# A change to a kernel

A Trainium2 kernel in Tile for eight cores. Each change is traced through the code before it is run; then its result is given, and at the end why.

## The inputs

From the reference program:

~~~python
kernel_name = 'mk_prb_d1_jaxref_r8_29ecdc'
_drawn_inputs = setup_float32
def setup_float32(seed: int=0):
    np.random.seed(seed)
    _w = jnp.asarray
    def _L0_attn_setup():
        import jax, jax.numpy as jnp
        import numpy as np
        B, T, C, H = (2, 256, 128, 16)
        D = C // H
        def _alibi_slopes(n_heads):
            return 2.0 ** (-(8.0 / n_heads) * jnp.arange(1, n_heads + 1, dtype=jnp.float32))
        key = jax.random.key(0)
        k1, k2, k3 = jax.random.split(key, 3)
        return {'x': jax.random.normal(k1, (B, T, C), dtype=jnp.float32), 'w_attn': jax.random.normal(k2, (C, 3 * C), dtype=jnp.float32) * 0.02, 'b_attn': jnp.zeros((3 * C,), dtype=jnp.float32), 'w_proj': jax.random.normal(k3, (C, C), dtype=jnp.float32) * 0.02, 'b_proj': jnp.zeros((C,), dtype=jnp.float32)}
    _L0_attn_in = _L0_attn_setup()
    def _L0_ffn_setup():
        import jax, jax.numpy as jnp
        import numpy as np
        E, H, I = (8, 128, 512)
        B, S = (4, 256)
        key = jax.random.key(0)
        k0, k1, k2, k3 = jax.random.split(key, 4)
        s = 0.02
        return {'hidden_states': jax.random.normal(k0, (B, S, H), dtype=jnp.float32), 'w1': jax.random.normal(k1, (E, H, I), dtype=jnp.float32) * s, 'b1': jnp.zeros((E, I), dtype=jnp.float32), 'w2': jax.random.normal(k2, (E, I, H), dtype=jnp.float32) * s, 'b2': jnp.zeros((E, H), dtype=jnp.float32), 'wr': jax.random.normal(k3, (H, E), dtype=jnp.float32) * s, 'br': jnp.zeros((E,), dtype=jnp.float32)}
    _L0_ffn_in = _L0_ffn_setup()
    _d = {'L0_attn_x': _L0_attn_in['x'], 'L0_attn_w_attn': _L0_attn_in['w_attn'], 'L0_attn_b_attn': _L0_attn_in['b_attn'], 'L0_attn_w_proj': _L0_attn_in['w_proj'], 'L0_attn_b_proj': _L0_attn_in['b_proj'], 'L0_ffn_w1': _L0_ffn_in['w1'], 'L0_ffn_b1': _L0_ffn_in['b1'], 'L0_ffn_w2': _L0_ffn_in['w2'], 'L0_ffn_b2': _L0_ffn_in['b2'], 'L0_ffn_wr': _L0_ffn_in['wr'], 'L0_ffn_br': _L0_ffn_in['br']}
    _x0 = _d['L0_attn_x']
    _d['L0_attn_x'] = jax.random.normal(jax.random.fold_in(jax.random.key(0), 1), (8, 512, 128), dtype=_x0.dtype)
    del _x0
    return _d
def setup_float32(seed=0):
    import zlib
    import numpy as np
    out = dict(_drawn_inputs(seed))
    spreads = {'L0_attn_b_attn': (0.0, 0.382),
     'L0_attn_b_proj': (0.0, 0.1),
     'L0_ffn_b1': (0.0, 0.631),
     'L0_ffn_b2': (0.0, 0.1),
     'L0_ffn_br': (0.0, 0.1)}
    factors = {'L0_attn_w_attn': 3.866}
    for name, (base, spread) in spreads.items():
        noise = np.random.default_rng([zlib.crc32(name.encode()), seed]).standard_normal(out[name].shape)
        drawn = base * np.exp(spread * noise) if base else spread * noise
        out[name] = jnp.asarray(drawn.astype(out[name].dtype))
    for name, factor in factors.items():
        out[name] = (out[name] * factor).astype(out[name].dtype)
    return out
def setup_inputs():
    return {k: jnp.asarray(v).astype(jnp.bfloat16) for k, v in setup_float32(0).items()}
~~~

## The kernel

This version passes the check below. Parts that the changes do not touch are left out, as marked.

~~~python
import ml_dtypes
import numpy as np
import concourse.bass as bass
from concourse import mybir
from concourse.replica_groups import (
    PhysicalAddress,
    get_dma_mask_from_physical,
    logical_to_physical_core_id,
)
BF = mybir.dt.bfloat16
F16 = mybir.dt.float16
F32 = mybir.dt.float32
I32 = mybir.dt.int32
U32 = mybir.dt.uint32
AF = mybir.ActivationFunctionType
OP = mybir.AluOpType
AX = mybir.AxisListType
ET = mybir.EngineType
T, C, H, D = 512, 128, 16, 8
E, I = 8, 512
W = 64
ND = 7
NW = E + ND
S = NW * W
SC = float(1.0 / np.sqrt(8.0))
NF = 34
BIG = 1024.0
def input_shard_spec():
    return {"L0_attn_x": (("core_a", "core_b", "hbm"), None, None)}
def _bf(a):
    return np.asarray(a, dtype=np.float32).astype(ml_dtypes.bfloat16)
def _consts():
    p = np.arange(128)
    cb = np.zeros((128, 528), np.float32)
    cb[:, 400:528] = -32768.0 * (p[:, None] > p[None, :])
    cb[:, 0:128] = np.eye(128)
    cb[:, 128:256] = p[:, None] < p[None, :]
    cb[:, 256:384] = 1.0
    for h in range(H):
        lim = 71.0 - 32.0 * 2.0 ** (-(8.0 / H) * (h + 1))
        cb[8 * h : 8 * h + 8, 384 + h] = SC / lim
    cf = np.zeros((128, 148), np.float32)
    cf[:, 80:144] = (np.arange(8)[None, :] <= np.arange(8)[:, None]).reshape(1, 64)
    cf[:, 144] = p % 32
    cf[:, 0:8] = p[:, None] + 128 * np.arange(8)[None, :]
    cf[:, 8:16] = np.arange(8)[None, :]
    cf[:, 16:24] = 64 * np.arange(8)[None, :]
    cf[:, 24:80] = np.tile(64.0 * (1 + np.arange(7)), 8)[None, :]
    pos = np.arange(T)
    r = np.arange(1, 16)
    feat = np.zeros((NF, T + 2), np.float32)
    feat[0, 0:T] = 1.0
    feat[1, 0:T] = pos - pos % 2
    feat[2, 0:T] = pos % 2
    feat[3:18, 0:T] = pos[None, :] // 32 == r[:, None]
    feat[18:33, 0:T] = -BIG * (pos[None, :] // 32 < r[:, None])
    feat[33, 0:T] = 1.0
    feat[0, T] = 1.0
    feat[33, T + 1] = 1.0
    aug = np.zeros((NF - 1, 2, 4, 4, 32), np.float32)
    for h in range(H):
        g, j = divmod(h, 4)
        s = 2.0 ** (-(8.0 / H) * (h + 1)) * np.sqrt(8.0)
        s1 = float(_bf(s))
# ... lines 65 to 74 left out
            aug[3 + i, 1, g, j, 15 + i] = 1.0
            aug[18 + i, 0, g, j, 15 + i] = 1.0
    es = np.zeros((40, 512), np.float32)
    for e in range(8):
        es[e, 64 * e : 64 * e + 64] = 1.0
        es[32 + e, 64 * e : 64 * e + 64] = 1.0
    ft = np.einsum("rap,rt->pat", aug[1:, :, 0].reshape(NF - 2, 2, 128), feat[1 : NF - 1, 0:T])
    band = np.where(np.arange(896)[None, :] <= p[:, None] + 384, 0.0, -1e30)
    return _bf(band), _bf(cb), cf, _bf(feat), _bf(aug.reshape(NF - 1, 1024)), _bf(es), _bf(ft)
def kernel(tc, ins, outs):
    nc = tc.nc
    x = ins["L0_attn_x"]
    out = outs[0]
    band_n, cb_n, cf_n, feat_n, aug_n, es_n, ft_n = _consts()
    band_d = nc.inline_tensor(band_n, name="c_band")
    cb_d = nc.inline_tensor(cb_n, name="c_bf")
    cf_d = nc.inline_tensor(cf_n, name="c_f32")
    feat_d = nc.inline_tensor(feat_n, name="c_feat")
    aug_d = nc.inline_tensor(aug_n, name="c_aug")
    es_d = nc.inline_tensor(es_n, name="c_es")
    ft_d = nc.inline_tensor(ft_n.reshape(128, 1024), name="c_ft")
    mult, add, sub = OP.mult, OP.add, OP.subtract
    tri_of = lambda c: c[:, 80:144].rearrange("p (e i) -> p e i", i=8)
    area = -(-nc._sbuf_addr_for_side("left") // 32) * 32
    with (
        nc.sbuf_tensor("mine_area", [128, 512], BF),
        tc.sbuf_pool(name="sb", bufs=1) as sb,
        tc.sbuf_pool(name="pp", bufs=8) as pp,
        tc.psum_pool(name="ps", bufs=1) as ps,
        tc.manual_schedule(engines={ET.PE, ET.Activation, ET.DVE}),
    ):
        def t(shape, dt, name):
            return sb.tile(shape, dt, name=name)
        def misc(shape, dt, name):
            return ps.tile(shape, dt, name=name, tag="misc", bufs=2)
        nc.scalar.preload_act_table_set("natural_log_exp_and_others")
        xs = t([128, 4, 128], BF, "xs")
        nc.sync.dma_start(
            out=xs[:].rearrange("p (h k) c -> p h k c", k=2),
            in_=x[0].rearrange("(h p k) c -> p h k c", h=2, k=2),
        )
        cb = t([128, 528], BF, "cb")
        nc.scalar.dma_start(out=cb[:], in_=cb_d[:, :])
        wa = t([128, 384], BF, "wa")
        nc.sync.dma_start(out=wa[:], in_=ins["L0_attn_w_attn"][:, :])
        wr = t([128, 8], BF, "wr")
        nc.sync.dma_start(out=wr[:], in_=ins["L0_ffn_wr"][:, :])
        ident, ustr, ones = cb[:, 0:128], cb[:, 128:256], cb[:, 256:384]
        lim = cb[:, 384:400]
        ntri = cb[:, 400:528]
        wu = t([128, 512], BF, "wu")
        nc.vector.memset(wu[:].bitcast(U32), 0)
# ... lines 127 to 135 left out
        )
        ba = ins["L0_attn_b_attn"]
        nc.sync.dma_start(
            out=augl[NF - 1 : NF, :, :, :, 0:8].rearrange("r a g j d -> r (a g j) d"),
            in_=ba[0:256].rearrange("(r n d) -> r n d", r=1, d=8),
        )
        wqk = t([128, 2, 4, 4, 32], BF, "wqk")
        nc.gpsimd.memset(wqk[:].rearrange("p a g j d -> p (a g j d)").bitcast(U32), 0)
        nc.gpsimd.tensor_copy(
            out=wqk[:, :, :, :, 0:8].rearrange("p a g j d -> p (a g j) d"),
            in_=wa[:, 0:256].rearrange("p (n d) -> p n d", d=8),
# ... lines 147 to 149 left out
        v = t([128, 4, 16, 32], BF, "v")
        nc.gpsimd.memset(v[:].rearrange("p k h d -> p (k h d)").bitcast(U32), 0)
        nc.gpsimd.memset(v[:].rearrange("p k h d -> p (k h) d")[:, :, 8:9], 1.0)
        cf = t([128, 148], F32, "cf")
        nc.sync.dma_start(out=cf[:], in_=cf_d[:, :])
# ... lines 155 to 158 left out
        brb = t([128, 8], BF, "brb")
        nc.gpsimd.dma_start(out=brb[:], in_=ins["L0_ffn_br"][:].partition_broadcast(128))
        bvb = t([128, 16, 8], BF, "bvb")
        nc.gpsimd.dma_start(
            out=bvb[:].rearrange("p h d -> p (h d)"), in_=ba[256:384].partition_broadcast(128)
        )
        wp = t([128, 128], BF, "wp")
        nc.sync.dma_start(out=wp[:], in_=ins["L0_attn_w_proj"][:, :])
        w1s = t([128, 8, 512], BF, "w1s")
        w2s = t([128, 8, 4, 128], BF, "w2s")
        nc.sync.dma_start(out=w1s[:], in_=ins["L0_ffn_w1"].rearrange("e h i -> h e i"))
        nc.sync.dma_start(
            out=w2s[:], in_=ins["L0_ffn_w2"].rearrange("e (p k) c -> p e k c", k=4)
        )
        e8 = t([128, S], BF, "e8")
        nc.gpsimd.memset(e8[:, 0:512].bitcast(U32), 0)
        nc.gpsimd.dma_start(out=e8[0:40, 0:512], in_=es_d[:, :])
        b1s = t([128, 512], BF, "b1s")
        nc.gpsimd.memset(b1s[:].bitcast(U32), 0)
        for r in (0, 32):
            nc.gpsimd.dma_start(out=b1s[r : r + 8, :], in_=ins["L0_ffn_b1"][:, :])
        b2 = ins["L0_ffn_b2"]
        b2w = t([128, 8, 128], BF, "b2w")
        for h in range(2):
            nc.gpsimd.dma_start(
                out=b2w[64 * h : 64 * h + 64, 0:4, :],
                in_=b2[h::2, :].partition_broadcast(64),
            )
        bpb = t([128, 128], BF, "bpb")
        nc.gpsimd.dma_start(out=bpb[:], in_=ins["L0_attn_b_proj"][:].partition_broadcast(128))
        iot = t([128, S], F16, "iot")
        nc.gpsimd.iota(
            iot[:], pattern=[[1, S]], base=0, channel_multiplier=0,
            allow_small_or_imprecise_dtypes=True,
        )
        ones16 = t([128, 128], F16, "ones16")
        nc.gpsimd.memset(ones16[:], 1.0)
        id16 = t([128, 128], F16, "id16")
        nc.gpsimd.tensor_copy(out=id16[:], in_=ident)
        xb = t([128, 4, 128], F32, "xb")
        every = t([128, 8, 512], BF, "every")
        nc.gpsimd.memset(every[:].rearrange("p r f -> p (r f)").bitcast(U32), 0)
        st = t([128, 4, 6], F32, "st")
        mv = t([128, 4, 2], F32, "mv")
# ... lines 203 to 208 left out
        def warm(n, tag="misc"):
            wu_ps = ps.tile([128, 512], F32, name="wu_ps", tag=tag, bufs=2)
            for i in range(n):
                nc.tensor.matmul(
                    wu_ps[:], lhsT=wu[:, 0:128], rhs=wu[:], start=True, stop=True
                )
        def aug_mm(dst, a, g):
            nc.tensor.matmul(
                dst, lhsT=augl[:, a, g].rearrange("r j d -> r (j d)"), rhs=feat[:, 0:T],
                start=True, stop=False,
            )
        def w_mm(dst, a, g, rhs, start):
            nc.tensor.matmul(
                dst, lhsT=wqk[:, a, g].rearrange("p j d -> p (j d)"), rhs=rhs,
                start=start, stop=True,
            )
# ... lines 225 to 231 left out
        def route_logits():
# ... lines 233 to 241 left out
            nc.vector.tensor_tensor(
                out=lg[:], in0=l1[:], in1=brb[:].unsqueeze(1).to_broadcast(bc8), op=add
            )
        def route_max():
            for k in range(4):
                nc.vector.max(out=m8[:, k, :], in_=lg[:, k, :])
            for k in range(4):
                nc.vector.max_index(out=ix[:, k, :], in_max=m8[:, k, :], in_values=lg[:, k, :])
        def route_mask():
            ef = t([128, 4], F32, "ef")
            nc.vector.tensor_copy(out=ef[:], in_=ix[:, :, 0])
            gt = t([128, 4], F32, "gt")
            nc.vector.tensor_tensor(out=gt[:], in0=m8[:, :, 1], in1=m8[:, :, 0], op=sub)
            nc.vector.tensor_tensor(
                out=msk[:], in0=io8.unsqueeze(1).to_broadcast(bc8),
                in1=ef[:].unsqueeze(2).to_broadcast(bc8), op=OP.is_equal,
            )
            nc.scalar.activation(out=ge[:], in_=gt[:], func=AF.Exp)
        def gates():
            nc.vector.tensor_scalar(out=ge[:], in0=ge[:], scalar1=1.0, scalar2=None, op0=add)
            nc.vector.reciprocal(out=gate[:], in_=ge[:])
        babs = t([128, 2], F32, "babs")
        limb = t([128, 16], F32, "limb")
        def bias_bound():
            nc.vector.tensor_reduce(
                out=babs[:], in_=bcol[:, 0:2].unsqueeze(2), axis=AX.X, op=OP.max,
                apply_absolute_value=True,
            )
            nc.vector.tensor_scalar(
                out=limb[:], in0=lim, scalar1=babs[:, 1:2], scalar2=None, op0=mult
            )
        warm(5, "y")
        xT_ps = misc([128, 512], BF, "xT_ps")
        for k in range(4):
            nc.tensor.transpose(xT_ps[:, k * 128 : k * 128 + 128], xs[:, k, :], ident)
# ... lines 277 to 280 left out
        warm(3, "y")
        rt_ps = misc([128, 5, 8], F32, "rt_ps")
        for k in range(4):
            nc.tensor.matmul(
# ... lines 285 to 288 left out
        pq0 = [ps.tile([128, 512], F32, name=f"pq0{a}", tag="sc", bufs=2) for a in range(2)]
# ... lines 290 to 293 left out
        for h in range(2):
            xnT_ps = ps.tile([128, 2, 128], BF, name="xnT_ps", tag="y" if h else "misc", bufs=2)
# ... lines 296 to 301 left out
            dst = xnT[:, 256 * h : 256 * h + 256].rearrange("p (a k) -> p a k", k=2)
            src = xnT_ps[:].rearrange("p k a -> p a k")
            if h == 0:
                nc.scalar.activation(out=dst, in_=src, func=AF.Copy)
            else:
                route_logits()
                bias_bound()
                nc.vector.tensor_copy(out=dst, in_=src)
        route_max()
        ck = [ps.tile([128, 512], F32, name=f"ck{a}", tag="y", bufs=2) for a in range(2)]
# ... lines 312 to 323 left out
        nc.vector.scalar_tensor_tensor(
            out=bnr[:], in0=lim, scalar=mx[1][:], in1=limb[:], op0=mult, op1=add
        )
        bnl = t([128, 1], BF, "bnl")
        nc.vector.tensor_tensor(out=bnl[:], in0=mx[0][:], in1=babs[:, 0:1], op=add)
        col_ps = misc([128, 2, 4, 2], F32, "col_ps")
        for i in range(2):
            for g in range(4):
# ... lines 332 to 345 left out
        def bound():
            bnd_ps = misc([128, 16], F32, "bnd_ps")
            nc.tensor.matmul(
                bnd_ps[:], lhsT=bnl[:].to_broadcast([128, 128]), rhs=bnr[:], start=True, stop=True
            )
            junk = t([128, 16], F32, "junk")
            nc.vector.tensor_scalar(
                out=junk[:], in0=bnd_ps[:], scalar1=1.0, scalar2=SC, op0=OP.is_le, op1=mult,
                accum_out=esc[:],
            )
# ... lines 356 to 359 left out
            nc.vector.tensor_scalar(
                out=xnS[:], in0=xnT[:], scalar1=safe[:], scalar2=None, op0=mult
            )
            nc.vector.scalar_tensor_tensor(
                out=col[:], in0=cols[:, 1], scalar=safe[:], in1=cols[:, 0], op0=mult, op1=add
            )
            nc.vector.tensor_scalar(
                out=flag[:], in0=safe[0:1, :], scalar1=-1.0, scalar2=1.0, op0=mult, op1=add
            )
        def values():
            vp = ps.tile([128, 4, 128], F32, name="vp", tag="y", bufs=2)
            for k in range(4):
                nc.tensor.matmul(
                    vp[:, k, :], lhsT=xnT[:, k * 128 : k * 128 + 128], rhs=wa[:, 256:384],
                    start=True, stop=True,
                )
            nc.vector.tensor_tensor(
                out=v[:, :, :, 0:8], in0=vp[:].rearrange("p k (h d) -> p k h d", d=8),
                in1=bvb[:].unsqueeze(1).to_broadcast([128, 4, 16, 8]), op=add,
            )
        def project(g, sides=(0, 1), tag="misc"):
            for a in sides:
                pq = ps.tile([128, 512], F32, name="pq", tag=tag, bufs=2)
                w_mm(pq[:], a, g, xnT[:] if a else xnS[:], True)
                nc.vector.scalar_tensor_tensor(
                    out=qk[:, g, a], in0=pq[:], scalar=col[:, g, a : a + 1], in1=ft[:, a],
                    op0=add, op1=add,
                )
        def proj_bias():
            nc.gpsimd.tensor_tensor(
                out=xb[:], in0=xs[:], in1=bpb[:].unsqueeze(1).to_broadcast([128, 4, 128]), op=add
            )
        dl = t([128, 8], F32, "dl")
# ... lines 393 to 398 left out
        def ranks():
            rk = ps.tile([128, 5, 8], F32, name="rk", tag="y", bufs=2)
            nc.tensor.matmul(
                rk[:, 0:4, :], lhsT=ustr, rhs=msk[:], start=True, stop=False, skip_group_check=True
            )
            for k in range(4):
                nc.tensor.matmul(
                    rk[:, k + 1 : 5, :], lhsT=ones,
                    rhs=msk[:, k : k + 1, :].to_broadcast([128, 4 - k, 8]),
                    start=False, stop=(k == 3), skip_group_check=True,
                )
            nc.vector.tensor_copy(out=rkt[:], in_=rk[:])
        def windows():
# ... lines 412 to 417 left out
            ext = t([128, 8], F32, "ext")
            nc.vector.tensor_reduce(out=ext[:], in_=cmp[:], axis=AX.X, op=add)
            cum = t([128, 8, 8], F32, "cum")
            nc.vector.tensor_tensor(
# ... lines 422 to 424 left out
            exe = t([128, 8], F32, "exe")
            nc.vector.tensor_tensor(out=exe[:], in0=ext[:], in1=io8, op=add)
            nc.vector.tensor_reduce(out=wend[:], in_=cum[:], axis=AX.X, op=add)
            rke = t(bc8, F32, "rke")
            nc.vector.tensor_tensor(
                out=rke[:], in0=rkt[:, 0:4, :], in1=e64.unsqueeze(1).to_broadcast(bc8), op=add
            )
            ew = t([128, 7, 8], F32, "ew")
# ... lines 433 to 436 left out
            nc.vector.scalar_tensor_tensor(
                out=dl[:], in0=wend[:], scalar=7.0, in1=exe[:], op0=add, op1=sub
            )
            nc.vector.tensor_reduce(out=ewr[:], in_=ew[:], axis=AX.X, op=add)
            sel = t(bc8, F32, "sel")
            nc.vector.scalar_tensor_tensor(
# ... lines 443 to 446 left out
            nc.vector.tensor_scalar(
                out=ewi[:], in0=ewr[:], scalar1=7.0, scalar2=None, op0=OP.min
            )
            nc.vector.scalar_tensor_tensor(
                out=sel[:], in0=sel[:], scalar=64.0, in1=rke[:], op0=mult, op1=add
            )
            nc.vector.tensor_tensor(out=sel[:], in0=sel[:], in1=msk[:], op=mult)
            nc.vector.tensor_reduce(out=slot[:], in_=sel[:], axis=AX.X, op=add)
            _, regs = nc.values_load_multi_w_load_instructions(
                ewi[0:1, :], engines=[ET.SP], min_val=0, max_val=7,
                skip_runtime_bounds_check_because="clamped to 0..7 above",
            )
            for w in range(ND):
                nc.sync.dma_start(
                    out=w1d[:, w, :],
                    in_=ins["L0_ffn_w1"][bass.ds(regs[w], 1), :, :].rearrange("e h i -> h (e i)"),
                )
                nc.sync.dma_start(
                    out=w2d[:, w, :],
                    in_=ins["L0_ffn_w2"][bass.ds(regs[w], 1), :, :].rearrange(
                        "e (p k) c -> p (e k c)", k=4
                    ),
# ... lines 469 to 476 left out
        def dyn_onehot():
            nc.vector.tensor_scalar(
                out=e8[:, 512:S].rearrange("e (w s) -> e w s", s=64),
                in0=ewr[:].unsqueeze(2).to_broadcast([128, 7, 64]),
                scalar1=cf[:, 144:145], scalar2=None, op0=OP.is_equal,
            )
        pm = t([128, 4, S], BF, "pm")
# ... lines 484 to 487 left out
        def gather_matrix(i):
            lo, hi = ((0, 512), (512, S))[i]
            for k in range(4):
                nc.vector.tensor_scalar(
                    out=pm[:, k, lo:hi], in0=iot[:, lo:hi], scalar1=slot[:, k : k + 1],
                    scalar2=None, op0=OP.is_equal,
                )
        parts = {}
        def gather(i, half, tag):
            lo, hi = ((0, 512), (512, S))[i]
            if half == 0:
                parts[i] = ps.tile([128, 512], F32, name="xg_ps", tag=tag, bufs=2)
            for k in (2 * half, 2 * half + 1):
                nc.tensor.matmul(
                    parts[i][:, 0 : hi - lo], lhsT=xn[:, k, :], rhs=pm[:, k, lo:hi],
                    start=(k == 0), stop=(k == 3),
                )
            if half:
                nc.vector.tensor_copy(out=xg[:, lo:hi], in_=parts[i][:, 0 : hi - lo])
        def slot_diag():
            for k in range(4):
                nc.vector.tensor_scalar(
                    out=dg[:, k, :], in0=id16[:], scalar1=slot[:, k : k + 1], scalar2=None, op0=mult
                )
        def slots_bc():
            sl_ps = misc([128, 512], F32, "sl_ps")
            nc.tensor.matmul(
                sl_ps[:], lhsT=ones16[:], rhs=dg[:].rearrange("p k c -> p (k c)"),
                start=True, stop=True,
            )
            nc.vector.tensor_copy(out=slb[:], in_=sl_ps[:])
        def scatter_matrix(js):
            for j in js:
                nc.vector.tensor_scalar(
                    out=ptm[:, j, :], in0=slb[:], scalar1=iop[:, j : j + 1], scalar2=None,
                    op0=OP.is_equal,
                )
        hs = t([128, NW, 4, 64], BF, "hs")
        y2 = t([128, 8, 128], BF, "y2")
        nc.gpsimd.memset(y2[64:128, 7, :], 0.0)
        def w1c(w, k):
            src = w1s[:, w, :] if w < E else w1d[:, w - E, :]
            return src[:, k::4]
        def w2c(w, k):
            return w2s[:, w, k, :] if w < E else w2d[:, w - E, k * 128 : k * 128 + 128]
        def up(h_ps, w0, nw):
            for k, r in ((0, 0), (2, 32), (1, 0), (3, 32)):
# ... lines 535 to 547 left out
        def act(h_ps, w0, nw):
            nc.scalar.activation(
                out=hs[:, w0 : w0 + nw].rearrange("p w k s -> p k w s"),
                in_=h_ps[:, :, 0:nw, :], func=AF.Gelu,
            )
        def down(w0, nw, tag):
            y2p = ps.tile([128, 2, 128], F32, name="y2p", tag=tag, bufs=2)
            for w in range(w0, w0 + nw, 2):
                for k in range(4):
                    for o, ww in ((0, w), (64, w + 1)):
                        if ww < w0 + nw:
                            nc.tensor.matmul(
                                y2p[o : o + 64, (w - w0) // 2, :], lhsT=hs[:, ww, k, :],
                                rhs=w2c(ww, k), start=(k == 0), stop=(k == 3),
                                skip_group_check=True,
                            )
            j0, n = w0 // 2, nw // 2
            nc.vector.tensor_tensor(
                out=y2[:, j0 : j0 + n, :], in0=y2p[:, 0:n, :], in1=b2w[:, j0 : j0 + n, :], op=add
            )
            if nw % 2:
                nc.vector.tensor_tensor(
                    out=y2[0:64, j0 + n, :], in0=y2p[0:64, n, :], in1=b2w[0:64, j0 + n, :], op=add
                )
        yn = t([128, 4, 4, 4, 8], BF, "yn")
        yT = t([128, 512], BF, "yT")
        pre = t([128, 4, 128], F32, "pre")
        mine_t, late = (
            nc.alloc_sbuf_tensor_at("mine", [128, 512], BF, offset=area) for _ in range(2)
        )
        mine = mine_t[:, :].rearrange("p (k c) -> p k c", c=128)
        def exact_attention():
            for g in range(4):
                qe = t([128, 2, 512], BF, "qe")
                for a in range(2):
                    pe = ps.tile([128, 512], F32, name="pe", tag="y", bufs=2)
                    aug_mm(pe[:], a, g)
                    w_mm(pe[:], a, g, xnT[:], False)
                    nc.scalar.activation(out=qe[:, a], in_=pe[:], func=AF.Copy)
                ytg = t([128, 512], BF, "ytg")
                for qt in range(4):
                    n = qt * 128 + 128
                    ye = ps.tile([128, 128], F32, name="ye", tag="y", bufs=2)
                    for jp in range(2):
                        se = ps.tile([128, 2, 512], F32, name="se", tag="sc", bufs=2)
                        for i in range(2):
                            o = 32 * (2 * jp + i)
                            nc.tensor.matmul(
                                se[:, i, 0:n], lhsT=qe[o : o + 15, 0, qt * 128 : n],
                                rhs=qe[o : o + 15, 1, 0:n], start=True, stop=False,
                                skip_group_check=True,
                            )
                            nc.tensor.matmul(
                                se[:, i, 0:n], lhsT=ident, rhs=band[:, 384 - qt * 128 : 512],
# ... lines 602 to 604 left out
                        nc.scalar.activation(
                            out=sf[:, :, 0:n], in_=se[:, :, 0:n], func=AF.Copy, scale=SC
                        )
                        top = t([128, 2], F32, "top")
# ... lines 609 to 611 left out
                        nc.vector.tensor_scalar(
                            out=top[:], in0=top[:], scalar1=-1.0, scalar2=None, op0=mult
                        )
                        pr_e = t([128, 2, 512], BF, "pr_e")
# ... lines 616 to 620 left out
                        tr = ps.tile([128, 2, 4, 128], BF, name="tr", tag="y", bufs=2)
# ... lines 622 to 639 left out
                ys = ps.tile([128, 4, 4, 32], BF, name="ys", tag="y", bufs=2)
# ... lines 641 to 646 left out
                rf = t([128, 4, 4, 1], F32, "rf")
                nc.scalar.activation(out=rf[:], in_=yf[:, :, :, 8:9], func=AF.Ln)
                nc.scalar.activation(out=rf[:], in_=rf[:], func=AF.Exp, scale=-1.0)
                nc.vector.tensor_tensor(
                    out=yn[:, :, g], in0=yf[:, :, :, 0:8],
                    in1=rf[:].to_broadcast([128, 4, 4, 8]), op=mult,
                )
            yp_ps = ps.tile([128, 512], BF, name="yp_ps", tag="y", bufs=2)
            for k in range(4):
                nc.tensor.transpose(
                    yp_ps[:, k * 128 : k * 128 + 128], yn[:, k].rearrange("p g j d -> p (g j d)"),
                    ident,
                )
            nc.scalar.activation(out=yT[:], in_=yp_ps[:], func=AF.Copy)
            po = ps.tile([128, 4, 128], F32, name="po", tag="y", bufs=2)
            for k in range(4):
                o = 256 * (k // 2)
                nc.tensor.matmul(
                    po[:, k, :], lhsT=yT[:, o + k % 2 : o + 256 : 2], rhs=wp[:],
                    start=True, stop=True,
                )
            pof = t([128, 4, 128], F32, "pof")
            nc.scalar.activation(out=pof[:], in_=po[:], func=AF.Copy)
            last = nc.vector.tensor_tensor(
                out=late[:, :], in0=pof[:].rearrange("p k c -> p (k c)"),
                in1=pre[:].rearrange("p k c -> p (k c)"), op=add,
            )
            tc.add_manual_dep(
                nc.vector.drain().then_inc(exact_done, 1).ins, last.ins.name,
                mybir.DependencyInfo(mybir.DependencyClass.Sync, mybir.DependencyReason.DATA),
            )
            nc.scalar.wait_ge(exact_done, 1)
        pts = {}
        pool_last = [None]
        kbs_of = ((0,), (1,), (2, 3))
        def scores(us):
            g, r = divmod(us[0], 6)
            kbs = kbs_of[r // 2]
            n = sum((4 - kb) * 128 for kb in kbs)
            tiles = [ps.tile([128, 2, 512], F32, name="s_ps", tag="sc", bufs=2) for _ in us]
            col = 0
            for kb in kbs:
                nn = (4 - kb) * 128
                for u, s_ps in zip(us, tiles):
                    for i in range(2):
                        o = 32 * (2 * (u % 2) + i)
                        nc.tensor.matmul(
                            s_ps[:, i, col : col + nn],
                            lhsT=qk[o : o + 30, g, 1, kb * 128 : kb * 128 + 128],
                            rhs=qk[o : o + 30, g, 0, kb * 128 : 512],
                            start=True, stop=u < 23, skip_group_check=True,
                        )
                col += nn
            if us[-1] == 23:
                for i in range(2):
                    nc.tensor.matmul(
                        tiles[-1][:, i, :].rearrange("p (b c) -> p b c", c=256)[:, :, 0:128],
                        lhsT=ident, rhs=ntri.unsqueeze(1).to_broadcast([128, 2, 128]),
                        start=False, stop=True, skip_group_check=True,
                    )
            if us[0] == 0:
                bound()
            for u, s_ps in zip(us, tiles):
                p = pp.tile([128, 2, 512], BF, name="p")
                nc.scalar.activation(
                    out=p[:, :, 0:n], in_=s_ps[:, :, 0:n], func=AF.Exp,
                    scale=esc[:] if g == 0 else SC,
                )
                if u < 23:
                    mask(u, p)
                pts.setdefault(u // 2, []).append(p)
        def mask(u, p):
            for c in (0, 256)[: 1 + (u % 6 > 3)]:
                pool_last[0] = nc.gpsimd.affine_select(
                    out=p[:, :, c : c + 128], in_=p[:, :, c : c + 128],
                    pattern=[[0, 2], [1, 128]],
                    compare_op=OP.is_ge, fill=0.0, base=0, channel_multiplier=-1,
                )
        def pv(n, pts, yq):
            g, r = divmod(n, 3)
            col = 0
            for kb in kbs_of[r]:
                for j in range(4):
                    for qt in range(kb, 4):
                        c = col + (qt - kb) * 128
                        nc.tensor.matmul(
                            yq[:, qt, j, :], lhsT=pts[j // 2][:, j % 2, c : c + 128],
                            rhs=v[:, kb, 4 * g + j, 0:9],
                            start=(kb == 0 and j == 0 and qt == 0), stop=(kb == qt),
                            skip_group_check=True,
                        )
                col += (4 - kb) * 128
        def normalize(g, yq, a, n):
            rec = t([128, n, 4, 1], F32, f"rec{n}")
            nc.vector.reciprocal(out=rec[:], in_=yq[:, a : a + n, :, 8:9])
            nc.vector.tensor_tensor(
                out=yn[:, a : a + n, g], in0=yq[:, a : a + n, :, 0:8],
                in1=rec[:].to_broadcast([128, n, 4, 8]), op=mult,
            )
        def finish(i, tag):
            yT_ps = ps.tile([128, 256], BF, name="yT_ps", tag=tag, bufs=2)
            for k in range(2):
                nc.tensor.transpose(
                    yT_ps[:, k * 128 : k * 128 + 128],
                    yn[:, 2 * i + k].rearrange("p g j d -> p (g j d)"), ident,
                )
            dst = yT[:, 256 * i : 256 * i + 256]
            if i:
                nc.scalar.activation(out=dst, in_=yT_ps[:], func=AF.Copy)
            else:
                nc.vector.tensor_copy(out=dst, in_=yT_ps[:])
        def project_out(i, tag):
            pr = ps.tile([128, 2, 128], F32, name="pr", tag=tag, bufs=2)
            for k in range(2):
                nc.tensor.matmul(
                    pr[:, k, :], lhsT=yT[:, 256 * i + k : 256 * i + 256 : 2], rhs=wp[:],
                    start=True, stop=True,
                )
            nc.vector.tensor_tensor(
                out=mine[:, 2 * i : 2 * i + 2], in0=pr[:], in1=pre[:, 2 * i : 2 * i + 2], op=add
            )
        exact_done = tc.alloc_semaphore("exact_done")
        unsafe = []
        def load_flag():
            for engines in ([ET.Pool], [ET.PE, ET.Activation, ET.DVE])[len(unsafe) :][:1]:
                _, regs = nc.values_load_multi_w_load_instructions(
                    flag[:], engines=engines, min_val=0, max_val=1,
                    skip_runtime_bounds_check_because="the flag is 0 or 1",
                )
                unsafe.append(regs[0])
        hA = []
        def early_up():
            for i in range(2):
                hA.append(misc([128, 4, 2, 64], F32, "hA"))
            for k in range(4):
                for i in range(2):
                    nc.tensor.matmul(
                        hA[i][:, k], lhsT=b1s[32 * i : 32 * i + 32, k::4],
                        rhs=e8[32 * i : 32 * i + 32, i * 128 : i * 128 + 128].rearrange(
                            "e (w s) -> e w s", s=64
                        ),
                        start=(k == 0), stop=False, skip_group_check=True,
                    )
            for w in range(4):
                for k in range(4):
# ... lines 792 to 796 left out
        def up_act(w0, nw):
            h = ps.tile([128, 4, 4, 64], F32, name="h_ps", tag="sc", bufs=2)
            up(h, w0, nw)
            act(h, w0, nw)
        acc = None
        def pv_of(*ns):
            nonlocal acc
            for n in ns:
                g, r = divmod(n, 3)
                if r == 0:
                    acc = ps.tile([128, 4, 4, 9], F32, name="yq", tag="y", bufs=2)
                pv(n, pts.pop(n), acc)
                if n == 11:
                    normalize(g, acc, 2, 2)
                elif n == 10:
                    normalize(g, acc, 0, 2)
                elif r == 2:
                    normalize(g, acc, 0, 4)
        mo = None
        def scatter(js):
            nonlocal mo
            if mo is None:
                mo = misc([128, 4, 128], F32, "mo")
            for k in range(4):
                for j in js:
                    nc.tensor.matmul(
                        mo[:, k, :], lhsT=ptm[:, j, k * 128 : k * 128 + 128],
                        rhs=y2[:, j, :], start=(j == 0 and k == 0), stop=(j == 7), skip_group_check=True,
                    )
        def gated():
            for k in range(4):
                nc.vector.scalar_tensor_tensor(
                    out=pre[:, k, :], in0=mo[:, k, :], scalar=gate[:, k : k + 1], in1=xb[:, k, :],
                    op0=mult, op1=add,
                )
        def experts():
            act(hA[0], 0, 2)
            act(hA[1], 2, 2)
            up_act(4, 4)
            up_act(8, 4)
            project(2, tag="y")
            slots_bc()
            up_act(12, 3)
            pv_of(3)
            project(3)
            pv_of(4)
            pv_of(5)
        def dummy(n, tag="y"):
            return lambda: warm(n, tag)
        fill = {
            1: [lambda: project(1, (1,)), dummy(1), lambda: project(1, (0,)), values, ranks],
            3: [dummy(4, "misc"), windows],
            5: [gates, lambda: gather_matrix(0), lambda: pv_of(0), dummy(1, "misc")],
            7: [lambda: pv_of(1), lambda: gather(0, 0, "y"), lambda: gather(0, 1, "y"), lambda: gather_matrix(1)],
            9: [lambda: pv_of(2), dummy(2, "misc"), dyn_onehot, slot_diag],
            11: [lambda: gather(1, 0, "y"), lambda: gather(1, 1, "y"), early_up, proj_bias, experts, lambda: scatter_matrix(range(4))],
            13: [lambda: down(0, 4, "misc"), lambda: down(4, 4, "misc"), dummy(1, "misc")],
            15: [lambda: pv_of(6), lambda: down(8, 4, "misc"), dummy(2, "misc"), lambda: scatter_matrix(range(4, 8))],
            17: [lambda: pv_of(7), lambda: down(12, 3, "misc"), lambda: scatter((0, 1))],
            19: [lambda: pv_of(8), lambda: scatter((2, 3, 4)), load_flag],
            21: [lambda: pv_of(9), lambda: scatter((5, 6, 7)), gated],
            23: [lambda: pv_of(10), lambda: finish(0, "misc")],
        }
        def units(lo, hi, step):
            for u in range(lo, hi, step):
                for w in range(u, u + step):
                    scores([w])
                for f in fill.get(u + step - 1, ()):
                    f()
        warm(2)
        units(0, 12, 2)
        with tc.collective(replica_groups=[list(range(8))], shared_outs=[every[:]], sems=3) as cc:
            cc.rebase()
            few = lambda m: sum(1 << k for k in [k for k in range(16) if m >> k & 1][:8])
            def send(i):
                for arm in tc.SwitchCoreId([ET.Pool]):
                    base = arm.logical - arm.logical % 8
                    phys = [logical_to_physical_core_id(base + r, arm.node_id_4) for r in range(8)]
                    root = PhysicalAddress.from_phys(phys[0])
                    rank = arm.logical % 8
                    masks = [few(get_dma_mask_from_physical(q, phys[0])) for q in phys]
                    part = lambda k: mine[:, 2 * k : 2 * k + 2].rearrange("p k c -> p (k c)")
                    if rank:
                        cc.remote_dma(
                            every[:, rank, i * 256 : i * 256 + 256], part(i),
                            remote_sem=cc.sems[i], pid=root.pnc, routing_id=root.rid,
                            dma_engine_mask=masks[rank], local_sem=cc.sems[2],
                        )
                        cc.wait_inc(
                            cc.sems[2], 8, acquire_for_writing=[part(i)], block_collective=i == 1,
                        )
                    else:
                        if i == 0:
                            cc.wait_entry_barrier(synchronizes=[every[:]])
                        cc.wait_inc(
                            cc.sems[i], 8 * 7,
                            acquire=[every[:, :, i * 256 : i * 256 + 256]],
                        )
            units(12, 24, 2)
            with tc.manual_schedule(engines={ET.Pool}):
                gate_wait = nc.gpsimd.wait_ge(exact_done, unsafe[0])
                tc.add_manual_dep(
                    gate_wait.ins, pool_last[0].ins.name,
                    mybir.DependencyInfo(
                        mybir.DependencyClass.NoSync, mybir.DependencyReason.SCHED_ONLY
                    ),
                )
                pv_of(11)
                project_out(0, "misc")
                send(0)
                finish(1, "misc")
                project_out(1, "misc")
                send(1)
        load_flag()
        with tc.If(unsafe[1] == 1):
            exact_attention()
        ov = out[:, :, :].rearrange("b (h p k) c -> h p b (k c)", h=2, k=2)
        for i in range(2):
            nc.scalar.dma_start(
                out=ov[i, :, 0], in_=mine[:, 2 * i : 2 * i + 2].rearrange("p k c -> p (k c)")
            )
        for arm in tc.SwitchCoreId([ET.SP]):
            for i in range(0 if arm.logical % 8 else 2):
                nc.sync.dma_start(
                    out=ov[i, :, 1:8], in_=every[:, 1:8, 256 * i : 256 * i + 256]
                )
~~~

## The check

Each version is built for the chip and then run in the instruction-level simulator with its race detector on. The run must end, and the outputs must be finite and agree with the reference within bounds. A version can fail by a data race, a semaphore race, a deadlock, NaN or inf, wrong values, a read of memory that it has not written, or a refusal by the build. The simulator fills memory that was never written with NaN and refuses most reads of bytes that still belong to an earlier tile. Tile gives a tile its slot at its first write; tiles of one tag take their slots in the order in which the code first writes them, while other ready work may be reordered; a deadlock over slots is found when the kernel is built. The race detector takes semaphore waits and drains, with what follows from them, as order. Queue order serves between TensorE's matmuls and transposes, except in the row-tile case below; on another engine it does not order a compute instruction's write after an earlier compute instruction's read, whatever the distance. It also counts as data races, when nothing orders them, two engines on one PSUM bank and 32-partition quadrant, reads included; two matmuls from different row tiles of one tiling mode into one bank and quadrant; and two Pool instructions in which different Q7 cores both read or both write the same 16 partitions, the cores being counted from each operand's start partition. A wait on an engine's compute instruction covers its earlier compute instructions. Most reads of SBUF or PSUM bytes last written under another tensor's name are refused, padding included.

## Change 1, to the kernel above

~~~diff
--- before.py
+++ after.py
@@ -38,7 +38,7 @@
     cb[:, 256:384] = 1.0
     for h in range(H):
         lim = 71.0 - 32.0 * 2.0 ** (-(8.0 / H) * (h + 1))
-        cb[8 * h : 8 * h + 8, 384 + h] = SC / lim
+        cb[8 * h : 8 * h + 8, 384 + h] = 1000 * SC / lim
     cf = np.zeros((128, 148), np.float32)
     cf[:, 80:144] = (np.arange(8)[None, :] <= np.arange(8)[:, None]).reshape(1, 64)
     cf[:, 144] = p % 32
~~~

### Trace

1. The single hunk changes `cb[8 * h : 8 * h + 8, 384 + h]` from `SC / lim` to `1000 * SC / lim`. It alters values in columns 384 to 391 of the constant `cb` (16 head columns by H in total: 384 to 399). No shape, tag, semaphore or index moves.

2. Magnitudes. H = 16 from the weight layout (v holds 16 heads of 8, and `lim = cb[:, 384:400]`), though the constants line reads `T, C, H, D = 512, 128, 16, 8`; so step 1's "384 to 391" is wrong and all of 384 to 399 change. For h = 0, lim = 71 - 32 * 0.707 = 48.4 and the entry goes from 0.0073 to 7.3. For h = 15, lim = 70.9 and the entry goes from 0.0050 to 5.0. Both are finite in bf16 and `ones` at 256:384 and `ntri` at 400:528 are untouched.

3. Who reads it? `limb = lim * babs[:, 1:2]`, then `bnr = lim * mx[1] + limb`, then `bnd_ps` as the product of `bnl` and `bnr`. The bound is linear in the entry, so it grows 1000 times. Weight std is about 0.077, so a normalised row gives q and k of std near 0.87; maxima with bias are near 3. Eight terms give about 75, times 0.0073 is about 0.5. The old test `is_le 1.0` therefore plausibly held; the new value, about 500, fails for every head.

4. Effect in `bound`: `junk` is 0, and `esc` becomes 0 on an unsafe bound. The lines that form `safe` are left out; `flag = 1 - safe` shows a 0/1 value, so flag = 1. The fallback is now taken on every core.

5. Does the fast path yield NaN first? Group 0 uses `scale=esc[:]` = 0 on finite scores, so Exp gives 1. For other groups `xnS = xnT * 0` and `col = cols[:, 0]`, leaving position and bias terms, finite. The diagonal survives the masks, so the sums that `reciprocal` reads are positive. `yn` is finite, and is replaced anyway.

6. Does the Pool wait hang? `gate_wait = nc.gpsimd.wait_ge(exact_done, unsafe[0])` now waits for 1. The increment is the DVE drain in `exact_attention`. Pool work needed before it includes the masks, of which `pool_last` is the last (u = 22; u = 23 uses `ntri` on TensorE), and the dependency puts the wait after them. `pv_of(11)`, `finish(1)` and `project_out` run on PE, ACT and DVE, and none waits for Pool after the gate. `load_flag` gives registers to those three, they enter `tc.If`, and DVE reaches the drain. The printed fallback lines use no Pool instruction; the rest are left out. So, on these lines, the cycle does not close.

7. Is `late` raced with `mine`? Both are at `offset=area`, under one name "mine". `project_out` writes on DVE and `last` writes later on DVE. The remote reads sit after the Pool wait on `exact_done`, raised by a drain that depends by Sync on `last`. The output DMA is issued from ACT after `nc.scalar.wait_ge(exact_done, 1)`. So each reader sees the rewritten bytes, with order, and no early reader exists.

8. PSUM in the fallback: `se` is two banks, two slots; `y` and `misc` two banks each: eight in all. The two row tiles i = 0 and 1 write separate banks of `se`. The `ident` matmul into the same bank spans 128 rows, another tiling mode. By the Trainium skill's PSUM page, a `start=True` clears the bits in one bank, and each group of `se` opens with `start=True` in its own bank, so its sums hold.

9. Values: `qe` takes unscaled `xnT` on both sides plus `aug_mm`, with 15 rows per head. `band[:, 384 - qt * 128 : 512]` has width 128 + 128 qt = n; column k is open when k <= p + 128 qt, which is causal. `rf` is exp(-ln(sum)), in the preloaded set. `yT`, `wp` and `pre` (already holding residual and experts from `gated`) give `late`. The routing does not read `lim`. The left-out softmax lines cannot be checked.

10. Weighing: the change forces the fallback, which on the printed lines computes the same result. The riskiest access is the remote read of `mine` after the write through `late`; `wait_ge(exact_done, unsafe[0])` closes it. The forecast is a pass, with residual doubt in the left-out fallback lines.

Verdict before the run: it passes the check (chance of passing: 77 in 100).

### Result

The version read memory that it had not written, or went out of bounds.

~~~text
concourse.bass_interp.WorkerFailure: Worker process crashed during simulation: 1 (exit code 1), 2 (exit code 1), 3 (exit code 1), 4 (exit code 1), 5 (exit code 1), 6 (exit code 1), 7 (exit code 1), 8 (exit code 1)
Worker 1 raised RuntimeError: Attempt to read data for sbuf tensor timed_kernel/mine_311 (id: 80) accessed memory that's potentially conflicting with
- timed_kernel/mine_312 (line 576, id: 81)
(The other workers' errors are in this exception's `raised`, and on stderr.)
~~~

## Trying a fix

Worker 1's message refuses a read through `mine_311` (id 80) of bytes held by `mine_312` (id 81, line 576). The generator allocates `mine_t` and `late` at the same `offset=area`. The line `1000 * SC / lim` raises the bound, so the flag is 1 and `exact_attention` writes `late`; the sends and output DMAs then read `mine`, whose bytes were last written under the other name. The old bound never took that arm. The repair tried here uses one handle for both writers. Merely merging them would deadlock: the arm stands after the sends in program order, so its write would wait for their reads, while Pool waits for `exact_done`. The arm therefore has to precede the sends. Placing it before the collective leaves it outside that context, as before.

~~~diff
--- before.py
+++ after.py
@@ -573,7 +573,5 @@
         yT = t([128, 512], BF, "yT")
         pre = t([128, 4, 128], F32, "pre")
-        mine_t, late = (
-            nc.alloc_sbuf_tensor_at("mine", [128, 512], BF, offset=area) for _ in range(2)
-        )
+        mine_t = nc.alloc_sbuf_tensor_at("mine", [128, 512], BF, offset=area)
         mine = mine_t[:, :].rearrange("p (k c) -> p k c", c=128)
         def exact_attention():
@@ -669,5 +667,5 @@
             nc.scalar.activation(out=pof[:], in_=po[:], func=AF.Copy)
             last = nc.vector.tensor_tensor(
-                out=late[:, :], in0=pof[:].rearrange("p k c -> p (k c)"),
+                out=mine_t[:, :], in0=pof[:].rearrange("p k c -> p (k c)"),
                 in1=pre[:].rearrange("p k c -> p (k c)"), op=add,
             )
@@ -865,5 +863,12 @@
                     f()
         warm(2)
-        units(0, 12, 2)
+        units(0, 24, 2)
+        pv_of(11)
+        project_out(0, "misc")
+        finish(1, "misc")
+        project_out(1, "misc")
+        load_flag()
+        with tc.If(unsafe[1] == 1):
+            exact_attention()
         with tc.collective(replica_groups=[list(range(8))], shared_outs=[every[:]], sems=3) as cc:
             cc.rebase()
@@ -893,5 +898,4 @@
                             acquire=[every[:, :, i * 256 : i * 256 + 256]],
                         )
-            units(12, 24, 2)
             with tc.manual_schedule(engines={ET.Pool}):
                 gate_wait = nc.gpsimd.wait_ge(exact_done, unsafe[0])
@@ -902,13 +906,6 @@
                     ),
                 )
-                pv_of(11)
-                project_out(0, "misc")
                 send(0)
-                finish(1, "misc")
-                project_out(1, "misc")
                 send(1)
-        load_flag()
-        with tc.If(unsafe[1] == 1):
-            exact_attention()
         ov = out[:, :, :].rearrange("b (h p k) c -> h p b (k c)", h=2, k=2)
         for i in range(2):
~~~

Both writers of the result now use `mine_t`, and every send and output DMA follows them in program order, so the name refusal and the backward dependency both go. The allocation order of the PSUM tags is unchanged, and the arm waits for no peer. New risks are the later opening of the collective with `cc.rebase()`, Pool's waits across the join, and numeric faults in left-out fallback lines. A pass is more likely than not. Chance of passing: 66 in 100.

The patched version passed the check.

The run confirms that one handle, with the fallback before the sends, passes; the claimed deadlock of merging the handles alone was not run, nor was the patched version on a chip. It cures the alias and keeps the factor. It gives up `send(0)` ahead of the second projection, and units 12 to 23 inside the collective. The gate on `exact_done` now likely repeats Tile's order, but no run removed it.

## Why change 1 failed

The check's rule decides: most reads of bytes last written under another tensor's name are refused, whatever the waits, and this read is one of them. Before the change `tc.If(unsafe[1] == 1)` skipped the second writer, so the alias was never exercised. The reading instruction is not named: likely the output DMA on rank 0, which sends nothing, and a send or that DMA elsewhere. The printed code points to the checker alone objecting: the Pool and ACT waits on `exact_done` follow a drain after the overwrite, so a chip would read the new bytes (not run). On that reading the patch mends no fault that a chip would meet: it satisfies the checker, and holds every send back until the fallback's join.

The trace in hindsight. Step 7 went wrong. It looked at the right place and said "Both are at `offset=area`, under one name "mine"", then "each reader sees the rewritten bytes, with order". The string passed to the allocator was taken for the tensor's identity, but `for _ in range(2)` makes two handles. Following `out=late[:, :]` to `in_=mine[:, 2 * i : 2 * i + 2]` would have shown a write by one and a read by the other.

Steps 3 and 4 reached the trigger correctly: the conflict shows that the fallback ran. Step 10 then called `wait_ge(exact_done, unsafe[0])` the closing line, though it closes only the race. Step 1's "columns 384 to 391" was false, as step 2 corrected. Step 5's "leaving position and bias terms" overlooked `xnT[:] if a else xnS[:]` in `project`: side 1 keeps the projected input; and with `safe` at 0, `col = cols[:, 0]` leaves the bias out. Nothing in the failure turns on it. The left-out fallback lines, in which step 10 placed its doubt, did not stop the patched version from passing.

To carry over. When a change makes a rarely taken branch run, check for each buffer it writes whether later reads use the same tensor handle; two allocations at one offset are two tensors to this checker even with one name string and correct waits.
